# A change to a kernel

A Trainium2 kernel in Tile for eight cores. Each change is traced through the code before it is run; then its result is given, and at the end why.

## The inputs

From the reference program:

~~~python
kernel_name = 'mk_recurrent_d1_jaxref_r4_0cc78c'
_drawn_inputs = setup_float32
def setup_float32(seed: int=0):
    np.random.seed(seed)
    _w = jnp.asarray
    def _L0_attn_setup():
        import jax, jax.numpy as jnp
        import numpy as np
        B, S, D = (2, 512, 1024)
        NH, NKV = (32, 8)
        HD = D // NH
        NREP = NH // NKV
        SCALE = HD ** (-0.5)
        key = jax.random.key(0)
        kx, kq, kk, kv, ko = jax.random.split(key, 5)
        s = 0.02
        return {'x': jax.random.normal(kx, (B, S, D), dtype=jnp.float32), 'wq': jax.random.normal(kq, (D, NH * HD), dtype=jnp.float32) * s, 'wk': jax.random.normal(kk, (D, NKV * HD), dtype=jnp.float32) * s, 'wv': jax.random.normal(kv, (D, NKV * HD), dtype=jnp.float32) * s, 'wo': jax.random.normal(ko, (NH * HD, D), dtype=jnp.float32) * s}
    _L0_attn_in = _L0_attn_setup()
    def _L0_ffn_setup():
        import jax, jax.numpy as jnp
        import numpy as np
        B, S, D, O, E, R = (2, 1024, 1024, 1024, 8, 16)
        TOP_K = 2
        SCALING = 32.0 / 16.0
        key = jax.random.key(0)
        k = jax.random.split(key, 6)
        x = jax.random.normal(k[0], (B, S, D), dtype=jnp.float32)
        W_base = jax.random.normal(k[1], (O, D), dtype=jnp.float32) * 0.02
        b_base = jax.random.normal(k[2], (O,), dtype=jnp.float32) * 0.02
        W_router = jax.random.normal(k[3], (E, D), dtype=jnp.float32) * 0.01
        lora_A = jax.random.normal(k[4], (E, R, D), dtype=jnp.float32) * (1.0 / np.sqrt(D))
        lora_B = jax.random.normal(k[5], (E, O, R), dtype=jnp.float32) * 0.02
        return {'x': x, 'W_base': W_base, 'b_base': b_base, 'W_router': W_router, 'lora_A': lora_A, 'lora_B': lora_B}
    _L0_ffn_in = _L0_ffn_setup()
    _d = {'L0_attn_x': _L0_attn_in['x'], 'L0_attn_wq': _L0_attn_in['wq'], 'L0_attn_wk': _L0_attn_in['wk'], 'L0_attn_wv': _L0_attn_in['wv'], 'L0_attn_wo': _L0_attn_in['wo'], 'L0_ffn_W_base': _L0_ffn_in['W_base'], 'L0_ffn_b_base': _L0_ffn_in['b_base'], 'L0_ffn_W_router': _L0_ffn_in['W_router'], 'L0_ffn_lora_A': _L0_ffn_in['lora_A'], 'L0_ffn_lora_B': _L0_ffn_in['lora_B']}
    _x0 = _d['L0_attn_x']
    _d['L0_attn_x'] = jax.random.normal(jax.random.fold_in(jax.random.key(0), 1), (2, 2048, 1024), dtype=_x0.dtype)
    del _x0
    return _d
def setup_float32(seed=0):
    import zlib
    import numpy as np
    out = dict(_drawn_inputs(seed))
    spreads = {}
    factors = {'L0_attn_wq': 8.0,
     'L0_attn_wk': 8.0,
     'L0_attn_wv': 3.862,
     'L0_attn_wo': 3.914,
     'L0_ffn_W_base': 4.694,
     'L0_ffn_b_base': 25.433,
     'L0_ffn_W_router': 8.0,
     'L0_ffn_lora_A': 8.0,
     'L0_ffn_lora_B': 8.0}
    for name, (base, spread) in spreads.items():
        noise = np.random.default_rng([zlib.crc32(name.encode()), seed]).standard_normal(out[name].shape)
        drawn = base * np.exp(spread * noise) if base else spread * noise
        out[name] = jnp.asarray(drawn.astype(out[name].dtype))
    for name, factor in factors.items():
        out[name] = (out[name] * factor).astype(out[name].dtype)
    return out
def setup_inputs():
    return {k: jnp.asarray(v).astype(jnp.bfloat16) for k, v in setup_float32(0).items()}
~~~

## The kernel

This version passes the check below. Parts that the changes do not touch are left out, as marked.

~~~python
import concourse.bass as bass
import concourse.tile as tile
from concourse import mybir
BF = mybir.dt.bfloat16
F32 = mybir.dt.float32
U32 = mybir.dt.uint32
AF = mybir.ActivationFunctionType
ALU = mybir.AluOpType
AX = mybir.AxisListType
ALL = ("core_a", "core_b", "hbm")
GROUP = [list(range(8))]
SCALE = 32.0 ** -0.5
SHIFT = 70.0 / SCALE
NEG = -1.0e30
WARM = 8
def input_shard_spec():
    return {
# ... lines 18 to 20 left out
        "L0_ffn_W_base": (ALL, None),
        "L0_ffn_b_base": (ALL,),
        "L0_ffn_lora_B": (None, ALL, None),
    }
def kernel(tc, ins, outs):
    nc = tc.nc
    x = ins["L0_attn_x"].flatten_outer_dims() if hasattr(ins["L0_attn_x"], "flatten_outer_dims") else ins["L0_attn_x"][:, :, :].flatten_outer_dims()
# ... lines 28 to 31 left out
    with ExitStack() as es:
        pool = lambda name, bufs: es.enter_context(tc.sbuf_pool(name=name, bufs=bufs))
        cst = pool("cst", 1)
        big = pool("big", 3)
# ... lines 36 to 39 left out
        ps_s = es.enter_context(tc.psum_pool(name="ps_s", bufs=2))
        ps_o = es.enter_context(tc.psum_pool(name="ps_o", bufs=1))
        ps_m = es.enter_context(tc.psum_pool(name="ps_m", bufs=2))
        def T(p, shape, dt, name, tag=None):
            return p.tile(shape, dt, name=name, tag=tag or name)
# ... lines 45 to 47 left out
        xo = [T(cst, [128, 1024], BF, f"xo{p}") for p in range(4)]
        def load_x(p):
            nc.sync.dma_start(out=xo[p][:], in_=x[bass.ds(row0 + p * 512, 128), :])
        load_x(0)
        load_x(1)
        wkv = T(cst, [128, 8, 64], BF, "wkv")
        nc.sync.dma_start(out=wkv[:, :, 0:32], in_=ins["L0_attn_wk"][:, :].rearrange("(k p) c -> p k c", p=128))
# ... lines 55 to 72 stand in the diff
        def const(shape, dt, name, fill, *sels, eng=None):
            t = T(cst, shape, dt, name)
            (eng or nc.gpsimd).memset(t[:], fill)
            for pattern, cmp, v, base, cm, rows in sels:
                nc.gpsimd.affine_select(out=t[rows, :], in_=t[rows, :], pattern=pattern, compare_op=cmp, fill=v, base=base, channel_multiplier=cm)
            return t
# ... lines 79 to 85 left out
        full = slice(0, 128)
        ident = const([128, 128], BF, "ident", 0.0, ([[-1, 128]], ALU.not_equal, 1.0, 0, 1, full))
        S9 = [zeros([128, 128], f"S9{p}", nc.vector) for p in range(4)]
# ... lines 89 to 92 left out
        KA = [T(cst, [128, 2048], BF, f"KA{b}") for b in range(2)]
        for b in range(2):
            nc.gpsimd.memset(KA[b][:].bitcast(U32), 0x3F803F80)
# ... lines 96 to 98 left out
        xT = [T(cst, [128, 9, 128], BF, f"xT{p}") for p in range(4)]
        RS = [T(cst, [128, 2], F32, f"RS{p}") for p in range(4)]
        VAL, VE, STT = {}, {}, {}
        def own_t(p):
            pt = T(ps_s, [128, 8, 128], BF, "ptr", tag="pS")
            for k in range(8):
                nc.tensor.transpose(pt[:, k, :], xo[p][:, 128 * k:128 * k + 128], ident[:])
            nc.scalar.copy(xT[p][:, 0:8, :], pt[:])
        def stat_half(p, h):
            if h == 0:
                STT[p] = T(sm, [128, 2, 6], F32, "st")
            nc.vector.bn_stats(STT[p][:, h, :], xo[p][:, 512 * h:512 * h + 512])
        def stat_pow(p):
            mv = T(sm, [128, 2], F32, "mv")
            nc.vector.bn_aggr(mv[:], STT[p][:])
            vals = T(cst, [128, 3], F32, f"vals{p}")
            ve = T(cst, [128, 1], F32, f"ve{p}")
            nc.vector.tensor_scalar(ve[:], mv[:, 1:2], 1e-5, None, op0=ALU.add)
            nc.gpsimd.tensor_tensor(vals[:, 1:2], ve[:], mhalf[:], op=ALU.pow)
            nc.vector.tensor_copy(vals[:, 0:1], mv[:, 0:1])
            nc.vector.tensor_copy(S9[p][:, 6:7], vals[:, 0:1])
            VAL[p], VE[p] = vals, ve
        def s9_values(p):
            vals, s9 = VAL[p], S9[p]
            nc.vector.tensor_tensor(vals[:, 2:3], VE[p][:], vals[:, 1:2], op=ALU.mult)
            nc.vector.tensor_copy(s9[:, 0:3], vals[:])
            nc.vector.tensor_tensor(s9[:, 3:6], vals[:], s9[:, 0:3], op=ALU.subtract)
        def stat_rows(p):
            s9_values(p)
            s9 = S9[p]
            pt = T(ps_s, [128, 128], BF, "ptr1", tag="pS")
            nc.tensor.transpose(pt[:], s9[:], ident[:])
            nc.vector.tensor_copy(xT[p][:, 8, :], pt[:])
        def stat_rs(p):
            nc.vector.tensor_copy(RS[p][:, 0:1], VAL[p][:, 1:2])
            nc.vector.tensor_scalar(RS[p][:, 1:2], VAL[p][:, 1:2], 0.5, None, op0=ALU.mult)
        def gather(dst, src, before=None, between=None):
            with tc.collective(replica_groups=GROUP, shared_outs=[dst[:]], sems=1) as cc:
                (s,) = cc.sems
                if before is not None:
                    before()
                inc = cc.remote_dma_broadcast_einops(dst[:].rearrange("p r k t -> p r (k t)"), src[:].rearrange("p k t -> p (k t)"), remote_sem=s, repeat="R p f -> S p R f")
                if between is not None:
                    between()
                cc.wait_inc(s, inc, acquire=[dst[:]])
        xall = [T(big, [128, 8, 9, 128], BF, f"xa{p}", tag="big") for p in range(3)]
        C = {}
        w9 = T(cst, [128, 192], BF, "w9")
        wbT = T(cst, [128, 10, 128], BF, "wbT")
        def sum_columns(src, n, name):
            o9 = T(cst, [n, 128], BF, name)
            nc.vector.memset(o9[:].bitcast(U32), 0)
            cs = T(sm, [n, 1], F32, name + "s")
            junk = T(ft, [128, 1024], BF, "junk", tag="f")
            nc.scalar.activation(junk[0:n, :], src, AF.Copy, scale=-1.0, accum_out=cs[:])
            nc.vector.tensor_copy(o9[:, 0:1], cs[:])
            nc.vector.tensor_copy(o9[:, 3:4], cs[:])
            nc.vector.tensor_tensor(o9[:, 6:7], cs[:], o9[:, 0:1], op=ALU.subtract)
            return o9
        def weight_sums():
            pc = T(ps_s, [128, 192], F32, "pc", tag="pS")
# ... lines 160 to 162 left out
                nc.tensor.matmul(pc[:, 0:128], onesq[:], wq[:, k, :], start=(k == 0), stop=(k == 7))
            chi = T(cst, [128, 192], BF, "chi")
            nc.vector.tensor_copy(chi[:], pc[:])
            clo = T(cst, [128, 192], F32, "clo")
            nc.vector.tensor_tensor(clo[:], pc[:], chi[:], op=ALU.subtract)
# ... lines 168 to 185 stand in the diff
            stat_half(0, 1)
            stat_pow(0)
            stat_half(1, 0)
            stat_rows(0)
        def between():
# ... lines 191 to 206 stand in the diff
            C["dmask"] = const([128, 128], BF, "dmask", 3.0e38, ([[1, 128]], ALU.is_ge, 0.0, 0, -1, full))
# ... lines 208 to 214 stand in the diff
            for pr in range(2):
                QA[1][pr] = zeros([128, 2048], f"QA1{pr}", nc.gpsimd)
            C["flag"] = const([128, 16], F32, "flag", 1.0)
            iota8 = T(cst, [128, 8], F32, "iota8")
            nc.gpsimd.iota(iota8[:], pattern=[[1, 8]], base=0, channel_multiplier=0, allow_small_or_imprecise_dtypes=True)
# ... lines 220 to 233 stand in the diff
        def dve(us, after=None):
            t = max(clk["dve"], clk["pe"] + LAT if after is None else after) + us
            clk["dve"] = t
            return t
        def act(us, after=None):
            t = max(clk["act"], clk["pe"] + LAT if after is None else after) + us
            clk["act"] = t
            return t
# ... lines 242 to 250 stand in the diff
            c = slice(512 * p, 512 * p + 512)
# ... lines 252 to 281 stand in the diff
                    for g in range(4):
                        nc.vector.tensor_copy(KT[b][32 * g:32 * g + 32, g, :], kvs[kr, 0:128])
                nc.vector.tensor_copy(KA[b][0:32, c], kvs[kr, :])
                nc.vector.tensor_copy(KA[b][64:96, c], kvs[kr, :])
            dve(0.8)
# ... lines 287 to 320 stand in the diff
            c = slice(512 * p, 512 * p + 512)
            mx = T(sm, [128, 4, 4], F32, "mx")
# ... lines 323 to 329 stand in the diff
                for j, i in enumerate(grp):
                    nc.tensor.matmul(ps[:, j], qs[:, 128 * i:128 * i + 128], KT[b][:, :, 0:nk], start=True, stop=True)
                if first:
                    tmp = T(ft, [128, 4, 128], F32, "tmpm", tag="f")
                    nc.vector.tensor_tensor(tmp[:], ps[:, 0], cmask[:].rearrange("p (o q) -> p o q", o=1).to_broadcast([128, 4, 128]), op=ALU.add)
                    nc.vector.tensor_reduce(mx[:, 0, :], tmp[:], axis=AX.X, op=ALU.max)
# ... lines 336 to 347 stand in the diff
            for h in range(4):
                r = 64 * (h % 2) + 32
                if p == 0 and h % 2:
                    nc.scalar.copy(QA[b][h // 2][r:r + 1, c], pm[32 * h:32 * h + 1, :])
# ... lines 352 to 358 stand in the diff
        PT = {}
        def units_of(p, b):
            us = []
            for kb in range(4 * p):
                for pr in range(2):
                    us.append([(kb, pr, 0, 0)])
# ... lines 365 to 369 left out
        def scores(p, b, unit):
            pS = T(ps_s, [128, 2, 512], F32, "pS")
            P = T(ptp, [128, 2, 512], BF, "P")
            diag = []
            for kb, pr, off, at in unit:
                n = 512 - off
                mask = p == 0 and kb == 0
                for g in range(2):
                    r = slice(64 * g, 64 * g + 64)
                    nc.tensor.matmul(pS[:, g, at:at + n], KA[b][r, 128 * kb:128 * kb + 128], QA[b][pr][r, 512 * p + off:512 * p + 512], start=True, stop=not mask, tile_position=(64 * g, 0))
                if mask:
                    for g in range(2):
                        r = slice(64 * g, 64 * g + 64)
                        nc.tensor.matmul(pS[:, g, 0:128], MA[r, :], MB[r, :], start=False, stop=True, tile_position=(64 * g, 0))
                if kb >= 4 * p:
                    diag.append(at)
                for g in range(2):
                    PT[p, b, kb, 2 * pr + g] = (P, g, at - off)
            nc.scalar.activation(P[:], pS[:], AF.Exp, scale=SCALE)
# ... lines 389 to 412 left out
        def normalise(p, b):
            rl = T(sm, [128, 4, 4, 1], F32, "rl")
            at = T(wk2, [128, 4, 4, 32], BF, "at")
            for i in range(2):
                sl = slice(2 * i, 2 * i + 2)
                nc.vector.reciprocal(rl[:, sl], acc[i][:, :, :, 32:33])
                nc.vector.tensor_tensor(at[:, sl], acc[i][:, :, :, 0:32], rl[:, sl].to_broadcast([128, 2, 4, 32]), op=ALU.mult)
            nc.vector.tensor_tensor(flag[:], flag[:], rl[:].rearrange("p a b c -> p (a b c)"), op=ALU.min)
# ... lines 421 to 444 stand in the diff
            lg = T(sm, [128, 8], F32, "lg")
            nc.vector.tensor_scalar(lg[:], pr_[:, 128:136], RS[p][:, 0:1], None, op0=ALU.mult)
            m8 = T(sm, [128, 8], F32, "m8")
            i8 = T(sm, [128, 8], U32, "i8")
            nc.vector.max_with_indices(m8[:], i8[:], lg[:])
# ... lines 450 to 461 left out
            yield 0, None, act(0.25, t) + LAT
            w1 = T(sm, [128, 2], F32, "w1")
            nc.vector.tensor_scalar(w1[:, 0:1], th[:], 1.0, None, op0=ALU.add)
            nc.vector.tensor_scalar(w1[:, 1:2], th[:], -1.0, 1.0, op0=ALU.mult, op1=ALU.add)
            nc.vector.tensor_scalar(e1[:], e1[:], w1[:, 0:1], None, op0=ALU.mult)
            wt = T(sm, [128, 8], F32, "wt")
            nc.vector.scalar_tensor_tensor(wt[:], e2[:], w1[:, 1:2], e1[:], op0=ALU.mult, op1=ALU.add)
# ... lines 469 to 486 stand in the diff
                    nc.tensor.matmul(pf[:], xT[p][:, k, :], ws[:, :, k, :], start=(k == 0), stop=False)
                    if k == 2:
                        yield 3, None, 0
                    if k == 5:
# ... lines 491 to 501 stand in the diff
            AR[p] = ar
            with tc.collective(replica_groups=GROUP, shared_outs=[ar[:]], sems=1) as cc:
                (s,) = cc.sems
                inc = cc.remote_dma_broadcast_einops(ar[:], attT[p][:].rearrange("p b (j t) -> p (b j) t", t=128), remote_sem=s, rearrange="R p S f -> S p R f")
                cc.wait_inc(s, inc, acquire=[ar[:]])
        def finish(p):
# ... lines 508 to 525 stand in the diff
                (s,) = cc.sems
                inc = cc.remote_dma_broadcast_einops(oa[:], yo[:], remote_sem=s, repeat="R p f -> S p R f")
                cc.wait_inc(s, inc, acquire=[oa[:]])
            for b in range(2):
                nc.sync.dma_start(out=out[b, 512 * p:512 * p + 512, :].rearrange("(j t) o -> t j o", t=128), in_=oa[:, 4 * b:4 * b + 4, :])
        def load_wo():
            yield 0, None, 0
            nc.vector.tensor_copy(wo[:, 0, 0:1], QS[0, 1][:, 0:1])
            dve(0.07)
# ... lines 535 to 553 stand in the diff
            yield 0, None, 0
            wr9 = sum_columns(wr_in[:], 8, "wr9")
# ... lines 556 to 610 stand in the diff
        for i, (p, b, u) in enumerate(units):
            start.setdefault((p, b), i)
        class Stream:
            def __init__(self):
                self.items = []
                self.cur = None
                self.next = None
            def add(self, when, make, need=None):
                self.items.append((when, make, need))
            def head(self, i):
                while self.cur is None and self.items:
                    when, make, need = self.items[0]
                    if i < when or (need is not None and not need()):
                        return None
                    self.items.pop(0)
                    self.cur = make()
                    self.next = next(self.cur, None)
                    if self.next is None:
                        self.cur = None
                return self.next if self.cur is not None else None
            def step(self):
                pe(self.next[0] * PASS)
# ... lines 633 to 640 stand in the diff
                return INF
            if h[1] == "acc" and owner[0] not in (None, n):
                return INF
            t = h[2]
            if h[1] is not None:
                t = max(t, min(slots))
            return t
        def do(n):
            h = ST[n].next
# ... lines 650 to 657 stand in the diff
        def run_clamps(force=None):
            while clamps and (clamps[0][1] <= clk["pe"] + 0.1 or (force is not None and clamps[0][0] <= force)):
                j, t, fn = clamps.pop(0)
                fn()
                pv_ready[j] = dve(0.33, t) + LAT
        def do_scores(n):
            for _ in range(n):
                i = state["i"]
                p, b, u = units[i]
                for j in (i - 2,):
                    if j in exp_done:
                        clk["pe"] = max(clk["pe"], exp_done[j] + 0.1)
                fn = scores(p, b, u)
                pe(0.263 + (0.109 if _ == 0 else 0))
                exp_done[i] = act(0.904)
                pv_ready[i] = exp_done[i] + LAT
                if fn is not None:
                    clamps.append((i, exp_done[i] + LAT, fn))
                    pv_ready[i] = INF
                pvq.append(i)
                state["i"] += 1
            pe(0.109)
        def scores_time():
            i = state["i"]
            if i >= N or len(pvq) > 4:
                return INF
            t = 0.0
            for j in (i, min(i + 1, N - 1)):
                p, b, u = units[j]
                if (p, b) not in MT:
                    return INF
                t = max(t, MT[p, b])
# ... lines 690 to 692 left out
        def do_pv():
            j = pvq.pop(0)
# ... lines 695 to 698 left out
            if u[0][0] == 4 * p + 2:
                normalise(p, b)
                t = dve(1.1) + LAT
                state["norm"] = t
                ST["N"].add(0, lambda: to_features(p, b, t))
                XT[p] = t + 6.0
        def pv_time():
            if not pvq:
                return INF
            j = pvq[0]
            if j != state["i"] - 1 or True:
                t = pv_ready[j]
            p, b, u = units[j]
            if t >= INF:
                t = exp_done[j] + 0.7
            if u[0][0] == 0 and u[0][1] == 0:
                t = max(t, state["norm"])
            return t
        S = ST["S"]
        ST["A"].add(0, lambda: project_kv(0))
        ST["A"].add(0, lambda: project_q(0, 0))
        S.add(0, lambda: standin(0, 0), lambda: (0, 0) in QS)
        ST["A"].add(0, lambda: project_v(0))
        ST["A"].add(0, lambda: project_q(0, 1))
        S.add(0, lambda: standin(0, 1), lambda: (1, 0) in QS)
        for p in range(1, 4):
            w = start[p - 1, 0]
            ST["A"].add(w, lambda p=p: project_kv(p), lambda p=p: p in gathered)
            ST["A"].add(w, lambda p=p: project_v(p))
            for b in range(2):
# ... lines 729 to 738 stand in the diff
        B.add(0, lambda: gate(2, 0))
        B.add(start[2, 0], lambda: finish(0), lambda: 0 in AR)
        B.add(0, lambda: gate(3, 0))
        for p in (1, 2):
            B.add(0, lambda p=p: finish(p), lambda p=p: p in AR)
# ... lines 744 to 756 stand in the diff
            if ts <= lim and paced:
                pick = "scores"
# ... lines 759 to 772 stand in the diff
            if pick == "scores":
                n = 2 if i + 1 < N else 1
                target += n * PACE[units[i][0]]
                passes = max(passes, target - 12.0)
                do_scores(n)
            elif pick == "pv":
                do_pv()
            else:
                passes += ST[pick].next[0]
                do(pick)
        run(finish(3))
~~~

## The check

Each version is built for the chip and then run in the instruction-level simulator with its race detector on. The run must end, and the outputs must be finite and agree with the reference within bounds. A version can fail by a data race, a semaphore race, a deadlock, NaN or inf, wrong values, a read of memory that it has not written, or a refusal by the build. The simulator fills memory that was never written with NaN and refuses most reads of bytes that still belong to an earlier tile. Tile gives a tile its slot at its first write; tiles of one tag take their slots in the order in which the code first writes them, while other ready work may be reordered; a deadlock over slots is found when the kernel is built. The race detector takes semaphore waits and drains, with what follows from them, as order. Queue order serves between TensorE's matmuls and transposes, except in the row-tile case below; on another engine it does not order a compute instruction's write after an earlier compute instruction's read, whatever the distance. It also counts as data races, when nothing orders them, two engines on one PSUM bank and 32-partition quadrant, reads included; two matmuls from different row tiles of one tiling mode into one bank and quadrant; and two Pool instructions in which different Q7 cores both read or both write the same 16 partitions, the cores being counted from each operand's start partition. A wait on an engine's compute instruction covers its earlier compute instructions. Most reads of SBUF or PSUM bytes last written under another tensor's name are refused, padding included.

## Change 1, to the kernel above

~~~diff
--- before.py
+++ after.py
@@ -55,18 +55,18 @@
         nc.sync.dma_start(out=wkv[:, :, 32:64], in_=ins["L0_attn_wv"][:, :].rearrange("(k p) c -> p k c", p=128))
         wq = T(cst, [128, 8, 128], BF, "wq")
         nc.sync.dma_start(out=wq[:], in_=ins["L0_attn_wq"][:, :].rearrange("(k p) c -> p k c", p=128))
+        load_x(2)
+        load_x(3)
         wb_in = T(wk2, [128, 1024], BF, "wb_in", tag="yo")
-        nc.sync.dma_start(out=wb_in[:], in_=ins["L0_ffn_W_base"][:, :])
         lb_in = T(cst, [128, 8, 16], BF, "lb_in")
-        nc.sync.dma_start(out=lb_in[:], in_=ins["L0_ffn_lora_B"][:, :, :].rearrange("e o r -> o e r"))
         bcol = T(cst, [128, 1], BF, "bcol")
-        nc.sync.dma_start(out=bcol[:], in_=ins["L0_ffn_b_base"][:].rearrange("(o a) -> o a", a=1))
         la_in = T(wk2, [128, 1024], BF, "la_in", tag="yo")
         wr_in = T(ft, [8, 1024], BF, "wr_in", tag="f")
-        def late_loads(gate_tile):
-            nc.vector.tensor_copy(xo[2][:, 0:1], gate_tile)
-            load_x(2)
-            load_x(3)
+        def late_loads(t):
+            nc.vector.tensor_copy(wb_in[:, 0:1], t)
+            nc.sync.dma_start(out=wb_in[:], in_=ins["L0_ffn_W_base"][:, :])
+            nc.sync.dma_start(out=lb_in[:], in_=ins["L0_ffn_lora_B"][:, :, :].rearrange("e o r -> o e r"))
+            nc.sync.dma_start(out=bcol[:], in_=ins["L0_ffn_b_base"][:].rearrange("(o a) -> o a", a=1))
             nc.sync.dma_start(out=la_in[:], in_=ins["L0_ffn_lora_A"][:, :, :].flatten_outer_dims())
             nc.sync.dma_start(out=wr_in[:], in_=ins["L0_ffn_W_router"][:, :])
         wo = T(cst, [128, 8, 1024], BF, "wo")
@@ -168,18 +168,6 @@
             nc.vector.tensor_scalar(clo[:], clo[:], C["cB"][:], None, op0=ALU.mult)
             nc.vector.scalar_tensor_tensor(w9[:], chi[:], C["cA"][:], clo[:], op0=ALU.mult, op1=ALU.add)
             late_loads(w9[:, 0:1])
-        def base_weights():
-            pt = T(ps_s, [128, 8, 128], BF, "ptr", tag="pS")
-            for k in range(8):
-                nc.tensor.transpose(pt[:, k, :], wb_in[:, 128 * k:128 * k + 128], ident[:])
-            nc.scalar.copy(wbT[:, 0:8, :], pt[:])
-            o9 = sum_columns(wb_in[:], 128, "wb9")
-            nc.vector.tensor_copy(o9[:, 2:3], bcol[:])
-            nc.vector.tensor_copy(o9[:, 5:6], bcol[:])
-            pt = T(ps_s, [128, 2, 128], BF, "ptr2", tag="pS")
-            nc.tensor.transpose(pt[:, 0, :], lb_in[:].rearrange("o e r -> o (e r)"), ident[:])
-            nc.tensor.transpose(pt[:, 1, :], o9[:], ident[:])
-            nc.vector.tensor_copy(wbT[:, 8:10, :], pt[:])
         def before():
             own_t(0)
             stat_half(0, 0)
@@ -191,16 +179,25 @@
             own_t(1)
             stat_half(1, 1)
             stat_pow(1)
-            stat_rows(1)
             C["cA"] = const([128, 1], F32, "cA", 0.0, ([[0, 1]], ALU.not_equal, -1.0, 0, 1, full), ([[0, 1]], ALU.not_equal, -1.0, -3, 1, full))
             C["cB"] = const([128, 1], F32, "cB", 0.0, ([[0, 1]], ALU.not_equal, -1.0, -6, 1, full))
+            stat_half(2, 0)
+            stat_half(2, 1)
+            stat_pow(2)
+            stat_rows(1)
+            own_t(2)
             C["sel"] = const([128, 128], BF, "sel", 0.0, ([[0, 128]], ALU.not_equal, 1.0, -1, 1, full), ([[0, 128]], ALU.not_equal, 1.0, -4, 1, full))
             weight_sums()
-            base_weights()
-            for p in range(2):
-                stat_rs(p)
+            stat_half(3, 0)
+            stat_half(3, 1)
+            stat_pow(3)
+            stat_rows(2)
             QA[0][1] = zeros([128, 2048], "QA01", nc.gpsimd)
             C["cmask"] = const([128, 128], F32, "cmask", 0.0, ([[-1, 128]], ALU.is_ge, NEG, 0, 1, full))
+            own_t(3)
+            stat_rows(3)
+            for p in range(4):
+                stat_rs(p)
             g0, g1 = slice(0, 64), slice(64, 128)
             C["MA"] = const([128, 128], BF, "MA", 1.0, *[([[1, 128]], ALU.is_ge, 0.0, -1, -2, g) for g in (g0, g1)])
             C["MB"] = const([128, 128], BF, "MB", -30000.0, *[([[-1, 128]], ALU.is_ge, 0.0, 0, 2, g) for g in (g0, g1)])
@@ -208,7 +205,7 @@
             C["zero"] = const([128, 128], BF, "zero", 0.0)
             for b in range(2):
                 nc.gpsimd.memset(V[b][:, :, 32:34], 2.0)
-            warm = T(ps_s, [128, 512], F32, "warm", tag="pS")
+            warm = T(ps_m, [128, 512], F32, "warm", tag="m")
             for _ in range(WARM):
                 nc.tensor.matmul(warm[:], ident[:], KA[0][:, 0:512], start=True, stop=True)
         def after():
@@ -220,14 +217,14 @@
             C["iota8"] = iota8
         gather(xall[0], xT[0], before, between)
         wball = T(cst, [128, 8, 10, 128], BF, "wball")
-        gather(wball, wbT, None, after)
+        gather(xall[1], xT[1], None, after)
         sel, cA, cB, cmask, MA, MB, dmask, zero, flag, iota8 = (C[n] for n in ("sel", "cA", "cB", "cmask", "MA", "MB", "dmask", "zero", "flag", "iota8"))
         laT = T(cst, [128, 9, 136], BF, "laT")
         PASS, LAT = 0.263, 0.22
         clk = {"pe": 0.0, "act": 0.0, "dve": 0.0}
         slots = [0.0, 0.0]
         INF = 1.0e9
-        held = []
+        owner = [None]
         deferred = []
         def pe(us):
             clk["pe"] += us
@@ -242,9 +239,11 @@
         def take():
             i = min((0, 1), key=lambda j: slots[j])
             slots[i] = INF
-            held.append(i)
-        def free(t, which=0):
-            slots[held.pop(which)] = t + LAT
+            return i
+        def free(t, i):
+            slots[i] = t + LAT
+        def close():
+            owner[0] = None
         QS, RB, KVS, QT, MT, KVT = {}, {}, {}, {}, {}, {}
         def project_kv(p):
             xa = xall[p]
@@ -252,30 +251,32 @@
             rb = [None, None]
             for b in range(2):
                 yield 1, "small", GT[p]
-                take()
+                sl = take()
                 prs = T(ps_m, [128, 512], F32, "prs", tag="m")
                 nc.tensor.matmul(prs[:], sel[:], xa[:, 4 * b:4 * b + 4, 8, :], start=True, stop=True)
                 rb[b] = T(ft, [128, 512], F32, f"rb{b}", tag="f")
-                if p == 0:
+                if p < 3:
                     nc.scalar.copy(rb[b][:], prs[:])
+                    free(act(0.478), sl)
                 else:
                     nc.vector.tensor_copy(rb[b][:], prs[:])
-                free(dve(0.6), -1)
+                    free(dve(0.6), sl)
                 RB[b, p] = rb[b]
             yield 3, "acc", 0
-            take()
+            sl = take()
             pkv = T(ps_m, [128, 512], F32, "pkv", tag="m")
             for k in range(9):
                 for b in range(2):
                     nc.tensor.matmul(pkv[64 * b:64 * b + 64, :], wkv[:, k, :] if k < 8 else w9[:, 128:192], xa[:, 4 * b:4 * b + 4, k, :], start=(k == 0), stop=(k == 8))
                 if k % 3 == 2 and k < 8:
                     yield 3, None, 0
+            close()
             kvs = T(wk2, [128, 512], BF, "kvs")
             for b in range(2):
                 r = slice(64 * b, 64 * b + 64)
                 nc.vector.tensor_tensor(kvs[r, :], pkv[r, :], rb[b][r, :], op=ALU.mult)
             t = dve(1.2)
-            free(t)
+            free(t, sl)
             for b in range(2):
                 kr = slice(64 * b, 64 * b + 32)
                 if p == 0:
@@ -287,34 +288,36 @@
             KVS[p], KVT[p] = kvs, t
         def project_v(p):
             yield 1, "small", KVT[p]
-            take()
+            sl = take()
             kvs = KVS[p]
             pv = T(ps_m, [128, 4, 4, 32], BF, "pvt", tag="m")
             for j in range(4):
                 nc.tensor.transpose(pv[:, j, :, :].rearrange("t a d -> t (a d)"), kvs[:, 128 * j:128 * j + 128], ident[:])
             for bb in range(2):
                 nc.vector.tensor_copy(V[bb][:, 4 * p:4 * p + 4, 0:32], pv[:, :, 2 * bb + 1, :])
-            free(dve(0.3), -1)
+            free(dve(0.3), sl)
         def project_q(p, b):
             xa = xall[p]
             c = slice(512 * p, 512 * p + 512)
             yield 3, "acc", 0
-            take()
+            sl = take()
             pq = T(ps_m, [128, 512], F32, "pq", tag="m")
             for k in range(9):
                 nc.tensor.matmul(pq[:], wq[:, k, :] if k < 8 else w9[:, 0:128], xa[:, 4 * b:4 * b + 4, k, :], start=(k == 0), stop=(k == 8))
                 if k % 3 == 2 and k < 8:
                     yield 3, None, 0
+            close()
             qs = T(wk2, [128, 512], BF, f"qs{b}")
             nc.vector.tensor_tensor(qs[:], pq[:], RB[b, p][:], op=ALU.mult)
             t = dve(0.6)
-            free(t)
+            free(t, sl)
             for h in range(4):
-                if p == 0:
+                if p < 3:
                     nc.scalar.copy(QA[b][h // 2][64 * (h % 2):64 * (h % 2) + 32, c], qs[32 * h:32 * h + 32, :])
+                    act(0.52, t + LAT)
                 else:
                     nc.vector.tensor_copy(QA[b][h // 2][64 * (h % 2):64 * (h % 2) + 32, c], qs[32 * h:32 * h + 32, :])
-            dve(0.8)
+                    dve(0.2)
             QS[b, p], QT[b, p] = qs, t + LAT
         def standin(p, b):
             qs = QS[b, p]
@@ -323,7 +326,7 @@
             groups = [(0,), (1,), (2, 3)] if p == 0 else [(0, 1), (2, 3)]
             for grp in groups:
                 yield 1, "small", QT[b, p]
-                take()
+                sl = take()
                 first = p == 0 and grp[0] == 0
                 nk = 128 if first else 64
                 ps = T(ps_m, [128, len(grp), 4, nk], F32, "psx", tag="m")
@@ -336,12 +339,12 @@
                     dve(0.6)
                 else:
                     nc.vector.tensor_reduce(mx[:, grp[0]:grp[0] + len(grp), :], ps[:], axis=AX.X, op=ALU.max)
-                free(dve(0.6), -1)
+                free(dve(0.6), sl)
             mb = mbt[b]
             nc.vector.tensor_scalar(mb[:].rearrange("p i (h z) -> p i h z", h=4)[:, :, :, 0], mx[:], SHIFT, -1.0, op0=ALU.add, op1=ALU.mult)
             t = dve(0.15) + LAT
             yield 1, "small", t
-            take()
+            sl = take()
             pm = T(ps_m, [128, 512], BF, "pm", tag="m")
             for i in range(4):
                 nc.tensor.transpose(pm[:, 128 * i:128 * i + 128], mb[:, i, :], ident[:])
@@ -352,7 +355,7 @@
                 else:
                     nc.vector.tensor_copy(QA[b][h // 2][r:r + 1, c], pm[32 * h:32 * h + 1, :])
             t = dve(1.35)
-            free(t, -1)
+            free(t, sl)
             MT[p, b] = t + LAT
         attT = {}
         acc = {}
@@ -421,24 +424,19 @@
             AT[p, b] = at
         def to_features(p, b, t):
             yield 1, "small", t
-            take()
+            sl = take()
             at = AT[p, b]
             pa = T(ps_m, [128, 512], BF, "pa", tag="m")
             for i in range(4):
                 nc.tensor.transpose(pa[:, 128 * i:128 * i + 128], at[:, i, :, :].rearrange("p h d -> p (h d)"), ident[:])
             nc.vector.tensor_copy(attT[p][:, b, :], pa[:])
-            free(dve(0.35), -1)
+            free(dve(0.35), sl)
             if b == 1:
                 exchange(p)
-                if p == 0:
-                    xall.append(T(big, [128, 8, 9, 128], BF, "xa3", tag="big"))
-                    gather(xall[3], xT[3])
-                    gathered.add(3)
-                    GT[3] = clk["pe"] + 10.0
         G = [T(cst, [128, 1024], BF, f"G{p}") for p in range(4)]
         def gate(p, wait):
             yield 2.5, "small", wait
-            take()
+            sl = take()
             pr_ = T(ps_m, [128, 136], F32, "prt", tag="m")
             for k in range(9):
                 nc.tensor.matmul(pr_[:], xT[p][:, k, :], laT[:, k, :], start=(k == 0), stop=(k == 8))
@@ -469,18 +467,18 @@
             hw = T(sm, [128, 8, 16], BF, "hw")
             nc.vector.tensor_tensor(hw[:], pr_[:, 0:128].rearrange("p (e r) -> p e r", e=8), wt[:].rearrange("p (e o) -> p e o", o=1).to_broadcast([128, 8, 16]), op=ALU.mult)
             t = dve(0.5)
-            free(t)
+            free(t, sl)
             yield 0.3, "small", t + LAT
-            take()
+            sl = take()
             hT = T(sm, [128, 128], BF, "hT")
             pth = T(ps_m, [128, 128], BF, "pth", tag="m")
             nc.tensor.transpose(pth[:], hw[:].rearrange("p e r -> p (e r)"), ident[:])
             nc.vector.tensor_copy(hT[:], pth[:])
             th_ = dve(0.15) + LAT
-            free(th_, -1)
+            free(th_, sl)
             for n in range(2):
                 yield 3, "acc", 0
-                take()
+                sl = take()
                 pf = T(ps_m, [128, 512], F32, "pf", tag="m")
                 ws = wball[:, 4 * n:4 * n + 4]
                 for k in range(8):
@@ -491,11 +489,12 @@
                         yield 4, None, th_
                 nc.tensor.matmul(pf[:], xT[p][:, 8, :], ws[:, :, 9, :], start=False, stop=False)
                 nc.tensor.matmul(pf[:], hT[:], ws[:, :, 8, :], start=False, stop=True)
+                close()
                 tt = T(ft, [128, 512], F32, "tt", tag="f")
                 nc.scalar.activation(tt[:], pf[:], AF.Tanh, scale=RS[p][:, 1:2])
                 yield 0, None, act(0.49) + LAT
                 nc.vector.scalar_tensor_tensor(G[p][:, 512 * n:512 * n + 512], tt[:], 1.0, pf[:], op0=ALU.add, op1=ALU.mult)
-                free(dve(0.6))
+                free(dve(0.6), sl)
         AR = {}
         def exchange(p):
             ar = T(wk2, [128, 8, 128], BF, "ar")
@@ -508,18 +507,19 @@
             ar = AR[p]
             yo = T(wk2, [128, 1024], BF, "yo")
             for n in range(2):
-                sl = slice(512 * n, 512 * n + 512)
+                cols = slice(512 * n, 512 * n + 512)
                 yield 3, "acc", XT[p]
-                take()
+                sl = take()
                 pp = T(ps_m, [128, 512], F32, "pp", tag="m")
                 for k in range(8):
-                    nc.tensor.matmul(pp[:], ar[:, k, :], wo[:, k, sl], start=(k == 0), stop=(k == 7))
+                    nc.tensor.matmul(pp[:], ar[:, k, :], wo[:, k, cols], start=(k == 0), stop=(k == 7))
                     if k % 3 == 2:
                         yield (3 if k == 2 else 2), None, 0
+                close()
                 y = T(ft, [128, 512], F32, "y", tag="f")
-                nc.vector.scalar_tensor_tensor(y[:], pp[:], RS[p][:, 0:1], G[p][:, sl], op0=ALU.mult, op1=ALU.mult)
-                free(dve(0.6))
-                nc.vector.tensor_tensor(yo[:, sl], y[:], xo[p][:, sl], op=ALU.add)
+                nc.vector.scalar_tensor_tensor(y[:], pp[:], RS[p][:, 0:1], G[p][:, cols], op0=ALU.mult, op1=ALU.mult)
+                free(dve(0.6), sl)
+                nc.vector.tensor_tensor(yo[:, cols], y[:], xo[p][:, cols], op=ALU.add)
                 dve(0.6)
             oa = T(big, [128, 8, 1024], BF, f"oa{p}", tag="big")
             with tc.collective(replica_groups=GROUP, shared_outs=[oa[:]], sems=1) as cc:
@@ -535,19 +535,19 @@
             nc.sync.dma_start(out=wo[:], in_=ins["L0_attn_wo"][:, :].rearrange("(k p) c -> p k c", p=128))
         def lora_weights():
             yield 2, "small", 0
-            take()
+            sl = take()
             pt = T(ps_m, [128, 8, 128], BF, "ptr", tag="m")
             for k in range(8):
                 nc.tensor.transpose(pt[:, k, :], la_in[:, 128 * k:128 * k + 128], ident[:])
             nc.vector.tensor_copy(laT[:, 0:8, 0:128], pt[:])
-            free(dve(0.6), -1)
+            free(dve(0.6), sl)
             yield 1, "small", 0
-            take()
+            sl = take()
             pt = T(ps_m, [128, 8, 8], BF, "ptr8", tag="m")
             for k in range(8):
                 nc.tensor.transpose(pt[:, k, :], wr_in[:, 128 * k:128 * k + 128], ident[0:8, 0:8])
             nc.vector.tensor_copy(laT[:, 0:8, 128:136], pt[:])
-            free(dve(0.1), -1)
+            free(dve(0.1), sl)
             yield 0, None, 0
             la9 = sum_columns(la_in[:], 128, "la9")
             act(1.0, 0)
@@ -556,55 +556,51 @@
             t = act(1.0, 0)
             t = dve(0.5, t + LAT)
             yield 1, "small", t + LAT
-            take()
+            sl = take()
             pt = T(ps_m, [128, 136], BF, "ptr3", tag="m")
             nc.tensor.transpose(pt[:, 0:128], la9[:], ident[:])
             nc.tensor.transpose(pt[:, 128:136], wr9[:], ident[0:8, 0:8])
             nc.vector.tensor_copy(laT[:, 8, :], pt[:])
-            free(dve(0.15), -1)
+            free(dve(0.15), sl)
         def run(*gens):
             for g in gens:
                 for _ in g:
                     pass
-        def own_pieces(p):
-            yield 2, "small", 3.0
-            take()
+        def base_weights():
+            yield 2, "small", 3.5
+            sl = take()
             pt = T(ps_m, [128, 8, 128], BF, "ptr", tag="m")
             for k in range(8):
-                nc.tensor.transpose(pt[:, k, :], xo[p][:, 128 * k:128 * k + 128], ident[:])
-            nc.scalar.copy(xT[p][:, 0:8, :], pt[:])
-            free(act(0.904), -1)
-        def late_stats():
-            yield 0, None, 6.0
-            def stats():
-                for p in (2, 3):
-                    stat_half(p, 0)
-                    stat_half(p, 1)
-                    stat_pow(p)
-                    dve(1.5)
-            gather(xall[1], xT[1], None, stats)
-            gathered.add(1)
-            t = clk["dve"] + 1.0
-            for p in (2, 3):
-                yield 0, None, t
-                s9_values(p)
-                t2 = dve(0.25) + LAT
-                yield 0.4, "small", t2
-                take()
-                pt = T(ps_m, [128, 128], BF, "ptr1", tag="m")
-                nc.tensor.transpose(pt[:], S9[p][:], ident[:])
-                nc.vector.tensor_copy(xT[p][:, 8, :], pt[:])
-                free(dve(0.15), -1)
-                stat_rs(p)
-                dve(0.15)
+                nc.tensor.transpose(pt[:, k, :], wb_in[:, 128 * k:128 * k + 128], ident[:])
+            nc.scalar.copy(wbT[:, 0:8, :], pt[:])
+            free(act(0.904), sl)
+            o9 = sum_columns(wb_in[:], 128, "wb9")
+            t = act(1.05)
+            nc.vector.tensor_copy(o9[:, 2:3], bcol[:])
+            nc.vector.tensor_copy(o9[:, 5:6], bcol[:])
+            t = dve(0.4, t + LAT)
+            yield 0.5, "small", t + LAT
+            sl = take()
+            pt = T(ps_m, [128, 2, 128], BF, "ptr2", tag="m")
+            nc.tensor.transpose(pt[:, 0, :], lb_in[:].rearrange("o e r -> o (e r)"), ident[:])
+            nc.tensor.transpose(pt[:, 1, :], o9[:], ident[:])
+            nc.vector.tensor_copy(wbT[:, 8:10, :], pt[:])
+            free(dve(0.2), sl)
+            gather(wball, wbT)
             gather(xall[2], xT[2])
             gathered.add(2)
+        def last_gather():
+            yield 0, None, 0
+            xall.append(T(big, [128, 8, 9, 128], BF, "xa3", tag="big"))
+            gather(xall[3], xT[3])
+            gathered.add(3)
+            GT[3] = clk["pe"] + 10.0
         prologue.close()
         es.enter_context(tc.manual_schedule(engines={E.PE, E.Activation, E.DVE, E.Pool}))
         flag, iota8 = C["flag"], C["iota8"]
-        GT, XT = {0: 0.0, 1: 16.5, 2: 24.5, 3: INF}, {}
-        wb_ready = 10.5
-        gathered = set()
+        GT, XT = {0: 0.0, 1: 9.0, 2: 24.5, 3: INF}, {}
+        wb_ready = 17.0
+        gathered = {1}
         units = [(p, b, u) for p in range(4) for b in range(2) for u in units_of(p, b)]
         N = len(units)
         start = {}
@@ -633,8 +629,7 @@
                 self.next = next(self.cur, None)
                 if self.next is None:
                     self.cur = None
-        ST = {n: Stream() for n in "NSAB"}
-        owner = [None]
+        ST = {n: Stream() for n in "NSLAB"}
         def start_time(n, i):
             h = ST[n].head(i)
             if h is None:
@@ -650,8 +645,6 @@
             if h[1] == "acc":
                 owner[0] = n
             ST[n].step()
-            if owner[0] == n and not any(v == INF for v in slots):
-                owner[0] = None
         exp_done, pv_ready, clamps = {}, {}, []
         pvq = []
         state = {"i": 0, "norm": 0.0, "passes": 0.0}
@@ -729,10 +722,9 @@
                 ST["A"].add(w, lambda p=p, b=b: project_q(p, b))
                 S.add(w, lambda p=p, b=b: standin(p, b), lambda p=p, b=b: (b, p) in QS)
         B = ST["B"]
-        B.add(0, lambda: own_pieces(2), lambda: (0, 0) in QS)
-        B.add(0, lambda: own_pieces(3))
-        B.add(0, lora_weights)
-        B.add(0, late_stats, lambda: (0, 0) in MT)
+        ST["L"].add(0, base_weights, lambda: (0, 0) in QS)
+        ST["L"].add(0, last_gather, lambda: 0 in AR)
+        B.add(0, lora_weights, lambda: (0, 0) in MT)
         B.add(0, lambda: gate(0, wb_ready))
         B.add(0, lambda: gate(1, wb_ready))
         B.add(0, load_wo, lambda: (0, 1) in QS)
@@ -744,13 +736,13 @@
         PACE = {0: 4.5, 1: 3.2, 2: 2.3, 3: 1.0}
         passes = 0.0
         target = 0.0
-        while state["i"] < N or pvq or any(ST[n].head(N) is not None or ST[n].items for n in "NSAB"):
+        while state["i"] < N or pvq or any(ST[n].head(N) is not None or ST[n].items for n in "NSLAB"):
             i = state["i"]
             now = clk["pe"]
             run_clamps()
             ts = scores_time()
             tv = pv_time()
-            tf = {n: start_time(n, i) for n in "NSAB"}
+            tf = {n: start_time(n, i) for n in "NSLAB"}
             lim = now + 0.02
             pick = None
             paced = passes >= target or i >= N
@@ -759,14 +751,14 @@
             elif len(pvq) > 3 and tv <= lim:
                 pick = "pv"
             else:
-                for n in "NSAB":
+                for n in "NSLAB":
                     if tf[n] <= lim:
                         pick = n
                         break
                 if pick is None and tv <= lim:
                     pick = "pv"
                 if pick is None:
-                    cand = [(tv + 0.01, "pv"), (ts, "scores")] + [(tf[n], n) for n in "NSAB"]
+                    cand = [(tv + 0.01, "pv"), (ts, "scores")] + [(tf[n], n) for n in "NSLAB"]
                     t, pick = min(cand)
                     assert t < INF, (i, N, pvq, tf, slots, owner)
                     clk["pe"] = max(now, t)
~~~

### Trace

1. Hunks in order.
 - Loads: `load_x(2)` and `load_x(3)` become early and ungated. The `wb_in`, `lb_in` and `bcol` loads move into `late_loads`, with the gate copy now on `wb_in[:, 0:1]`.
 - `base_weights` leaves the prologue.
 - `between` gains statistics, transposes and rows for pieces 2 and 3 (tags "st", "mv", "pS").
 - `warm` moves to `ps_m` tag "m".
 - The second prologue gather is now `xall[1]`.
 - `held` gives way to explicit slot numbers and `close()`.
 - `project_kv` and `project_q` use ScalarE for p < 3.
 - `to_features` loses the `xall[3]` gather; `finish` renames its slice to `cols`.
 - `base_weights` becomes a generator that ends with the `wball` and `xall[2]` gathers, and `last_gather` is new; both run on stream "L".
 - `gathered` starts as {1}, and `lora_weights` waits for `(0, 0) in MT`.

2. Early loads. `xo` has its own tag per p, so the only writer before a read is `load_x(p)`. `stat_half(2, 0)` and `own_t(2)` come after it in the code. The old copy into `xo[2][:, 0:1]` was only a gate. `wb_in` is now written by the VectorE copy and then wholly by its DMA, a write after a write that Tile orders. The gate reads `w9[:, 0:1]`, written on the line before the call of `late_loads`. `lb_in` and `bcol` are read only in the new `base_weights`, after their loads are issued.

3. Pieces 2 and 3 in `between`. `stat_pow(1)` reads the second "st" before `stat_half(2, 0)` makes the third, and `stat_pow(2)` precedes the fourth, so at most two are live. `stat_rows(p)` follows `stat_pow(p)` for p = 1, 2, 3, so `VAL` and `VE` exist. `S9` was built for four pieces. `cA` and `cB` still precede `weight_sums`. `stat_rs` for all four comes after `stat_pow(3)`. Each "pS" tile is filled and copied out before the next is made. Chunks 0..7 of `xT[p]` come from ScalarE and chunk 8 from VectorE, both before any gather of `xT[p]`.

4. `warm` in `ps_m`: [128, 512] F32 is 2048 bytes, one bank, the size `prs` and `pkv` use under tag "m". Only TensorE touches it. The next tile there is also a matmul output with `start=True`, and its 128-row operands give the same row tile. By the Trainium skill's PSUM page, matmuls complete in program order, so no second engine meets that bank unordered.

5. Could the new slot bookkeeping let a third "m" tile be traced while two are held? `take()` sets one entry to INF and `free(t, i)` restores that one. `start_time` raises t to `min(slots)`, which is INF with both held, so no stream that needs a slot is picked. After `close()` in `gate`, `pf` is still held and another "acc" may take the second slot. The holder's next yield is `0, None, act(0.49) + LAT`, which needs no slot. `pkv` plus `pr_` also ends, since their continuations are None yields. `do` sets `owner[0] = n` before `step()`, so a `close()` in a later segment clears it. All printed `free` calls pass an index, and the `finish` slice no longer collides with `sl`.

6. ScalarE copies. `rb[b]` is written from `prs` by ScalarE and read by VectorE. For p = 1, 2, `QA` is written by ScalarE from `qs`, with columns `c` disjoint by p; p = 0 used the same partition shift. Tile places the waits to TensorE.

7. Is `wball` gathered before `gate` reads it? First trip: L is admitted once `(0, 0) in QS`. Its first segment has time 3.5. Its second has `t + LAT` from the modelled ScalarE and VectorE clocks, roughly 11 (four 0.52 copies, 0.904, 1.05, 0.4 on top of about 6). `gate(0, wb_ready)` starts no earlier than 17.0, behind `lora_weights`, and L is scanned before B. So the `wball` gather is traced first. The `wball` tile has its own tag and first write there.

8. Tag "big" has three buffers. Writes run xa0, xa1, xa2, then xa3, then oa0. xa3 needs the readers of xa0: `project_kv(0)` and both `project_q(0, b)`, all traced before `exchange(0)` can set `AR[0]`. `last_gather` waits for `0 in AR` and is ready at time 0, ahead of B in the scan. `finish(0)` also needs `start[2, 0]` and several passes. `project_kv(3)` needs `3 in gathered`, set after `xall.append`. The order holds.

9. Tag "yo": `wb_in`, `la_in`, then the `yo` tiles. `wb_in` is last read in `base_weights` and `la_in` in `lora_weights`, which precedes the gates and `finish(0)` on B. Nothing waits on itself.

10. Tag "f" in `ft`. `wr_in` is written in `late_loads` and lives until `sum_columns(wr_in[:], 8, "wr9")`. Before, `project_kv(1)` needed `late_stats`, which followed `lora_weights` on B, so `wr_in` was dead by then. Now `gathered = {1}` and `GT[1]` is 9.0, and `lora_weights` waits for `MT[0, 0]`. A trace may therefore hold `wr_in`, rb0 and rb1 of p = 1 and then write `junk`: four at once. With three buffers, `junk` on ScalarE would wait for `project_q(1, 0)` on VectorE, which stands behind the copy of `cs`: a cycle. The `ft` pool line is left out, so its buffer count is unknown. The first `junk`, in `base_weights`, comes after `project_q(0, 0)` and meets only `wr_in` and rb1, so three suffice there.

11. Collectives. Every core runs the same order: xa0, xa1, then in L `wball`, xa2. `exchange(0)` precedes xa3 because `AR[0]` is its condition. Each takes its `s` from `cc.sems` and waits for the `inc` of its own send.

12. Weighing. No read precedes its writer, and the slot accounting balances. The riskiest new access is the read of `wball` in `gate`, closed by `wb_ready = 17.0` and L standing ahead of B. What stays open is the `ft` depth of step 10: a deadlock if the pool has three buffers and `junk` falls between `project_kv(1)` and `project_q(1, 0)`. That rests on an unseen line, so the forecast is a pass, with deadlock the nearest alternative.

Verdict before the run: it passes the check (chance of passing: 64 in 100).

### Result

The version passed the check.

## Why change 1 passed

A near version read memory that it had not written, or went out of bounds:

~~~text
concourse.bass_interp.WorkerFailure: Worker process crashed during simulation: 3 (exit code 1), 4 (exit code 1), 6 (exit code 1), 8 (exit code 1)
Worker 3 raised RuntimeError: Attempt to read data for sbuf tensor xT3_181 (id: 37) accessed memory that's partially uninitialized
(The other workers' errors are in this exception's `raised`, and on stderr.)
~~~

From that version to this one (the hunks that bear on the fault; 5 others are left out):

~~~diff
--- before.py
+++ after.py
@@ -56,16 +56,16 @@
         wq = T(cst, [128, 8, 128], BF, "wq")
         nc.sync.dma_start(out=wq[:], in_=ins["L0_attn_wq"][:, :].rearrange("(k p) c -> p k c", p=128))
+        load_x(2)
+        load_x(3)
         wb_in = T(wk2, [128, 1024], BF, "wb_in", tag="yo")
-        nc.sync.dma_start(out=wb_in[:], in_=ins["L0_ffn_W_base"][:, :])
         lb_in = T(cst, [128, 8, 16], BF, "lb_in")
-        nc.sync.dma_start(out=lb_in[:], in_=ins["L0_ffn_lora_B"][:, :, :].rearrange("e o r -> o e r"))
         bcol = T(cst, [128, 1], BF, "bcol")
-        nc.sync.dma_start(out=bcol[:], in_=ins["L0_ffn_b_base"][:].rearrange("(o a) -> o a", a=1))
         la_in = T(wk2, [128, 1024], BF, "la_in", tag="yo")
         wr_in = T(ft, [8, 1024], BF, "wr_in", tag="f")
-        def late_loads(gate_tile):
-            nc.vector.tensor_copy(xo[2][:, 0:1], gate_tile)
-            load_x(2)
-            load_x(3)
+        def late_loads(t):
+            nc.vector.tensor_copy(wb_in[:, 0:1], t)
+            nc.sync.dma_start(out=wb_in[:], in_=ins["L0_ffn_W_base"][:, :])
+            nc.sync.dma_start(out=lb_in[:], in_=ins["L0_ffn_lora_B"][:, :, :].rearrange("e o r -> o e r"))
+            nc.sync.dma_start(out=bcol[:], in_=ins["L0_ffn_b_base"][:].rearrange("(o a) -> o a", a=1))
             nc.sync.dma_start(out=la_in[:], in_=ins["L0_ffn_lora_A"][:, :, :].flatten_outer_dims())
             nc.sync.dma_start(out=wr_in[:], in_=ins["L0_ffn_W_router"][:, :])
@@ -197,14 +180,23 @@
             stat_half(1, 1)
             stat_pow(1)
-            stat_rows(1)
             C["cA"] = const([128, 1], F32, "cA", 0.0, ([[0, 1]], ALU.not_equal, -1.0, 0, 1, full), ([[0, 1]], ALU.not_equal, -1.0, -3, 1, full))
             C["cB"] = const([128, 1], F32, "cB", 0.0, ([[0, 1]], ALU.not_equal, -1.0, -6, 1, full))
+            stat_half(2, 0)
+            stat_half(2, 1)
+            stat_pow(2)
+            stat_rows(1)
+            own_t(2)
             C["sel"] = const([128, 128], BF, "sel", 0.0, ([[0, 128]], ALU.not_equal, 1.0, -1, 1, full), ([[0, 128]], ALU.not_equal, 1.0, -4, 1, full))
             weight_sums()
-            base_weights()
-            for p in range(2):
-                stat_rs(p)
+            stat_half(3, 0)
+            stat_half(3, 1)
+            stat_pow(3)
+            stat_rows(2)
             QA[0][1] = zeros([128, 2048], "QA01", nc.gpsimd)
             C["cmask"] = const([128, 128], F32, "cmask", 0.0, ([[-1, 128]], ALU.is_ge, NEG, 0, 1, full))
+            own_t(3)
+            stat_rows(3)
+            for p in range(4):
+                stat_rs(p)
             g0, g1 = slice(0, 64), slice(64, 128)
             C["MA"] = const([128, 128], BF, "MA", 1.0, *[([[1, 128]], ALU.is_ge, 0.0, -1, -2, g) for g in (g0, g1)])
@@ -437,9 +434,4 @@
             if b == 1:
                 exchange(p)
-                if p == 0:
-                    xall.append(T(big, [128, 8, 9, 128], BF, "xa3", tag="big"))
-                    gather(xall[3], xT[3])
-                    gathered.add(3)
-                    GT[3] = clk["pe"] + 10.0
         G = [T(cst, [128, 1024], BF, f"G{p}") for p in range(4)]
         def gate(p, wait):
@@ -575,43 +567,39 @@
                 for _ in g:
                     pass
-        def own_pieces(p):
-            yield 2, "small", 3.0
+        def base_weights():
+            yield 2, "small", 3.5
             sl = take()
             pt = T(ps_m, [128, 8, 128], BF, "ptr", tag="m")
             for k in range(8):
-                nc.tensor.transpose(pt[:, k, :], xo[p][:, 128 * k:128 * k + 128], ident[:])
-            nc.scalar.copy(xT[p][:, 0:8, :], pt[:])
+                nc.tensor.transpose(pt[:, k, :], wb_in[:, 128 * k:128 * k + 128], ident[:])
+            nc.scalar.copy(wbT[:, 0:8, :], pt[:])
             free(act(0.904), sl)
-        def late_stats():
-            yield 0, None, 6.0
-            def stats():
-                for p in (2, 3):
-                    stat_half(p, 0)
-                    stat_half(p, 1)
-                    stat_pow(p)
-                    dve(1.5)
-            gather(xall[1], xT[1], None, stats)
-            gathered.add(1)
-            t = clk["dve"] + 1.0
-            for p in (2, 3):
-                yield 0, None, t
-                s9_values(p)
-                t2 = dve(0.25) + LAT
-                yield 0.4, "small", t2
-                sl = take()
-                pt = T(ps_m, [128, 128], BF, "ptr1", tag="m")
-                nc.tensor.transpose(pt[:], S9[p][:], ident[:])
-                nc.vector.tensor_copy(xT[p][:, 8, :], pt[:])
-                free(dve(0.15), sl)
-                stat_rs(p)
-                dve(0.15)
+            o9 = sum_columns(wb_in[:], 128, "wb9")
+            t = act(1.05)
+            nc.vector.tensor_copy(o9[:, 2:3], bcol[:])
+            nc.vector.tensor_copy(o9[:, 5:6], bcol[:])
+            t = dve(0.4, t + LAT)
+            yield 0.5, "small", t + LAT
+            sl = take()
+            pt = T(ps_m, [128, 2, 128], BF, "ptr2", tag="m")
+            nc.tensor.transpose(pt[:, 0, :], lb_in[:].rearrange("o e r -> o (e r)"), ident[:])
+            nc.tensor.transpose(pt[:, 1, :], o9[:], ident[:])
+            nc.vector.tensor_copy(wbT[:, 8:10, :], pt[:])
+            free(dve(0.2), sl)
+            gather(wball, wbT)
             gather(xall[2], xT[2])
             gathered.add(2)
+        def last_gather():
+            yield 0, None, 0
+            xall.append(T(big, [128, 8, 9, 128], BF, "xa3", tag="big"))
+            gather(xall[3], xT[3])
+            gathered.add(3)
+            GT[3] = clk["pe"] + 10.0
         prologue.close()
         es.enter_context(tc.manual_schedule(engines={E.PE, E.Activation, E.DVE, E.Pool}))
         flag, iota8 = C["flag"], C["iota8"]
-        GT, XT = {0: 0.0, 1: 16.5, 2: 24.5, 3: INF}, {}
-        wb_ready = 10.5
-        gathered = set()
+        GT, XT = {0: 0.0, 1: 9.0, 2: 24.5, 3: INF}, {}
+        wb_ready = 17.0
+        gathered = {1}
         units = [(p, b, u) for p in range(4) for b in range(2) for u in units_of(p, b)]
         N = len(units)
@@ -735,7 +723,6 @@
                 S.add(w, lambda p=p, b=b: standin(p, b), lambda p=p, b=b: (b, p) in QS)
         B = ST["B"]
-        ST["L"].add(0, lambda: own_pieces(2), lambda: (0, 0) in MT)
-        ST["L"].add(0, lambda: own_pieces(3))
-        ST["L"].add(0, late_stats)
+        ST["L"].add(0, base_weights, lambda: (0, 0) in QS)
+        ST["L"].add(0, last_gather, lambda: 0 in AR)
         B.add(0, lora_weights, lambda: (0, 0) in MT)
         B.add(0, lambda: gate(0, wb_ready))
~~~

The easiest place to break is the read of `xT[3]` by its gather. Tile draws order from the sequence in which the code emits accesses, so a gather emitted before the writers of `xT[3]` reads unwritten bytes and gets no wait. The check refuses such a read.

Here `own_t(3)` writes chunks 0 to 7 and `stat_rows(3)` writes chunk 8, both inside `between`, before any stream starts. `load_x(3)` stands ungated above them, and `last_gather` is emitted much later, on `0 in AR`. No modelled clock can reverse that.

The near version wrote `xT[3]` in `own_pieces(3)` and in the loop of `late_stats`, both on stream L behind `own_pieces(2)`, which was admitted by `(0, 0) in MT`. Its `gather(xall[3], xT[3])` stood in `to_features`, on stream N, right after `exchange(p)` for p = 0, and nothing printed tied it to L's progress. The message names `xT3_181` as partially uninitialized but not the reader. `gate(3, 0)` also reads `xT[3]`, but in both versions whose stream order is printed it stands on B behind `finish(0)`, which needs `0 in AR`, so the gather is emitted first; whichever read was refused, the gather already stood ahead of a writer.

The first kernel has the same unguarded gather in `to_features`. There `own_pieces` was admitted earlier, by `(0, 0) in QS`, on stream B, and `late_stats` followed `lora_weights` with the condition `(0, 0) in MT`. No printed condition protected it, only the emission order that the modelled times gave. The refusal rule is the check's, and the message shows it.

On a chip. No chip run of this version is shown, and a pass in the simulator leaves that open.

The trace in hindsight. The forecast was right. Step 3 decided it with "both before any gather of `xT[p]`", and step 8 put the last gather behind `0 in AR`. Step 12 ranks the `wball` read as the riskiest access, while the near run failed on `xT3_181`, which step 3 had already closed without weighing it.

Step 7 rests on a guessed base of "about 6"; its sum is 6 + 2.08 + 0.904 + 1.05 + 0.4 plus two LAT of 0.22, about 10.9, below 17.0. Step 10 rests on the unseen `ft` line. The pass settles that no slot cycle arises in the emitted order, but not how many buffers `ft` has.

To carry over. When a Python-side scheduler chooses the order in which streams emit code, check for every gather that each part of its source is written in earlier-emitted code or behind an explicit condition, rather than by modelled times alone.
